# A change to a kernel

A Trainium2 kernel in raw Bass. Each change is traced through the code before it is run; then its result is given, and at the end why.

## The inputs

From the reference program:

~~~python
kernel_name = 'mk_seq_preln_d1_jaxref_r8_e315f4'
~~~

The reference program's inputs, by name, type and shape:

~~~text
L0_attn_x: float32 [1, 2048, 128]
L0_attn_W_in: float32 [576, 128]
L0_attn_dw_weight: float32 [256, 4]
L0_attn_dw_bias: float32 [256]
L0_attn_W_bc: float32 [4096, 256]
L0_attn_W_out: float32 [128, 256]
L0_attn_skip: float32 [256]
L0_attn_A_log: float32 [32, 32]
L0_attn_dt_bias: float32 [32]
L0_ffn_W1: float32 [512, 128]
L0_ffn_b1: float32 [512]
L0_ffn_W2: float32 [128, 512]
L0_ffn_b2: float32 [128]
L0_ffn_scale: float32 []
~~~

## The kernel

This version passes the check below. Parts that the changes do not touch are left out, as marked.

~~~python
from contextlib import ExitStack
import numpy as np
import concourse.bass as bass
from concourse import mybir
F32 = mybir.dt.float32
BF16 = mybir.dt.bfloat16
ALU = mybir.AluOpType
ACT = mybir.ActivationFunctionType
P = 128
T = 2048
DM = 128
DI = 256
NH = 32
NS = 32
DH = DI // NH
KC = 4
FF = 512
L = 32
TB = 256
NB = T // TB
CH = TB // L
G = NH // 4
GC = G * CH
HG = GC // 2
TT = T // P
NQ = 4
U = G * TB
LN_EPS = 1e-5
NORM_EPS = 1e-8
DT_MIN, DT_MAX, K_MAX = 1e-4, 0.1, 0.5
FG = 4
FT = T // FG
def mixer_kernel(nc, a):
    with ExitStack() as ctx:
        def sb(name, shape, dt=F32):
            return ctx.enter_context(nc.sbuf_tensor(name, shape, dt))
        def sem(name):
            return ctx.enter_context(nc.semaphore(name))
# ... lines 39 to 58 left out
        x4 = sb("x4", [P, TB])
        xt = sb("xt", [P, 2, DM])
        raw = sb("raw", [P, NQ, GC, L])
        x4b = sb("x4b", [3 * NH, TB], BF16)
        rt = sb("rt", [P, TB])
        rt3_all = sb("rt3", [P, NQ, TB], BF16)
        rt3 = rt3_all[0:3 * NH]
# ... lines 66 to 68 left out
        alpha = sb("alpha", [P, GC, L])
        rec_t = sb("rec_t", [P, 2, 2, HG])
        Z = sb("Z", [P, 2, GC, L + 1])
        S = sb("S", [P, 2, GC, L + 1])
        E = sb("E", [P, 2, GC, L])
        C = sb("C", [P, 2, GC, L])
        VR = sb("VR", [P, 2, TB + KC - 1])
        V = sb("V", [P, 2, TB])
        GS = sb("GS", [P, 2, TB])
        YG = sb("YG", [P, 2, TB])
        carry = sb("carry", [P, 2, G, DH])
        ub = sb("ub", [P, GC, L])
        vb = sb("vb", [P, 2, 2, G, 4 * DH])
        VT = YG[:, :, :].rearrange("p a (c l) -> p a c l", l=L)
        psi_end = rt3_all[:, 0:2, :].rearrange("p q t -> p (q t)").bitcast(F32).rearrange(
            "p (i k g c) -> p i k g c", i=2, k=2, g=G)
        rt_hi = VR[:, 0, KC - 1:].bitcast(BF16)[:, 0:TB]
        rt_mid = VR[:, 0, KC - 1:].bitcast(BF16)[:, TB:2 * TB]
        rt_lo = VR[:, 1, KC - 1:].bitcast(BF16)[:, 0:TB]
        raw_flat = raw[:, :].rearrange("p q a l -> p q (a l)")
        kraw = [raw_flat[:, 1, 512 * gh:512 * gh + 512].rearrange("p (a m) -> p a m", m=4 * DH) for gh in range(2)]
        st_t, st_z, st_s = (raw_flat[:, 1, 1024 + 128 * i:1152 + 128 * i].rearrange(
            "p (k g d) -> p k g d", k=2, g=G) for i in range(3))
        conv = raw_flat[:, 1, 1408:1920].rearrange("p (h t) -> p h t", h=2)
        kin = raw_flat[:, 2, 0:1024].rearrange("p (c k g d) -> p c k g d", c=CH, k=2, g=G)
        hist = raw_flat[:, 3, 0:1024].rearrange("p (c k g d) -> p c k g d", c=CH, k=2, g=G)
        st = [carry] + [hist[:, c] for c in range(1, CH)] + [carry]
        GM = raw[:, 0]
        ET = raw[:, 2:4]
        sq = C[:, 0].rearrange("p a b -> p (a b)").rearrange("p (k c) -> p k c", k=2)
        xT4 = raw[:, 0].rearrange("p a b -> p (a b)")
        xres = raw[:, 2].rearrange("p a b -> p (a b)")
        xsplit = [raw[:, 1].rearrange("p a b -> p (a b)").bitcast(BF16)[:, T * k:T * k + T] for k in range(2)]
        xsplit.append(raw[:, 3].rearrange("p a b -> p (a b)").bitcast(BF16)[:, 0:T])
        xin = E[:, 0].rearrange("p a b -> p (a b)").rearrange("p (i d) -> p i d", d=DM)
        par = C[:, :].rearrange("p a b c -> p (a b c)")[:, 0:TT * 4 * NH].rearrange("p (i k h) -> p i k h", k=4, h=NH)
        tmpf = C[:, :].rearrange("p a b c -> p (a b c)")[:, 2048:4096].rearrange("p (k i h) -> p k i h", k=4, h=NH)
        wv = w_bc[:, :, :].rearrange("p a b -> p (a b)")
        w1 = wv[:, 0:FF]
# ... lines 108 to 116 left out
        ps = ctx.enter_context(nc.psum_tensor("ps", [P, 8, 512], F32))
        psf = ps[:, :, :].rearrange("p b c -> p (b c)")
        def slot(gh):
            return psf[:, 1024 * gh:1024 * gh + 1024]
        def slot3(gh):
            return slot(gh).rearrange("p (a l) -> p a l", l=L)
        w_loaded = sem("w_loaded")
# ... lines 124 to 130 left out
        x4_ready = sem("x4_ready")
# ... lines 132 to 137 left out
        coef_used = sem("coef_used")
# ... lines 139 to 144 left out
        tail_ready = sem("tail_ready")
# ... lines 146 to 150 left out
        nrm_mm = sem("nrm_mm")
        root = sem("root")
        rt_step = sem("rt_step")
        rt3_ready = sem("rt3_ready")
        r_mm = sem("r_mm")
        normed = sem("normed")
# ... lines 157 to 168 left out
        st_step = sem("st_step")
        st_ready = sem("st_ready")
        vb_ready = sem("vb_ready")
        y_mm = sem("y_mm")
# ... lines 173 to 175 left out
        ffn_w = sem("ffn_w")
        lt_moved = sem("lt_moved")
        fv = sem("fv")
        fa = sem("fa")
        fp = sem("fp")
        h_mm = sem("h_mm")
        h_ready = sem("h_ready")
        o_mm = sem("o_mm")
        o_step = sem("o_step")
        stored = sem("stored")
        REC = 2 * 2 * L
        EC = 22
        RT = 7
        PRO_XN = 2 * TT + 2 + 1
        PRO_EXP = 2 * TT + 2 + TT + 3
        PRO_PAR = PRO_EXP + 21
        PRO_SPLIT = PRO_PAR + 4
        PRO_ACT = 1 + 4 + 3 + 4
        FV_XN = 4 + TT
        block = ctx.enter_context(nc.Block())
        loads = [(w_in, a["w_in"]), (coef, a["sel"]), (a_ch, a["A_ch"]), (band, a["band"]), (ident, a["ident"]),
                 (causal, a["causal"]), (conv_w, a["conv_w"]), (conv_b, a["conv_b"]), (skip, a["skip"]),
                 (w_out, a["w_out"])]
        NLOAD = len(loads) + 7
        @block.sync
        def _(sp):
            sp.dma_start(xin, a["x"].rearrange("(i p) d -> p i d", p=P)).then_inc(x_loaded, 16)
            for dst, src in loads:
                full = dst[:, :] if len(dst.shape) == 2 else dst[:, :, :]
                sp.dma_start(full, src).then_inc(w_loaded, 16)
            sp.dma_start(dt_bias[:, :], a["dt_bias"].partition_broadcast(P)).then_inc(w_loaded, 16)
            for r in range(0, P, NH):
# ... lines 208 to 210 left out
            xtiles = a["x"].rearrange("(b i p) d -> b p i d", i=2, p=P)
            x4_dram = a["x4"]
            sp.wait_ge(pro_act, PRO_ACT)
            sp.dma_start(x4_dram, xT4).then_inc(x4_stored, 16)
            sp.wait_ge(x4_stored, 16)
            x4_blocks = x4_dram.rearrange("p (b t) -> b p t", t=TB)
            for k in range(3):
                if k == 0:
                    sp.wait_ge(pro, PRO_SPLIT)
                sp.dma_start(a["x4b"][NH * k:NH * k + NH, :], xsplit[k][0:NH, :]).then_inc(x4_stored, 16)
            sp.wait_ge(x4_stored, 64)
            x4b_blocks = a["x4b"].rearrange("p (b t) -> b p t", t=TB)
            def block_rows(b):
                sp.dma_start(x4[:, :], x4_blocks[b]).then_inc(x4_ready, 16)
                sp.dma_start(x4b[:, :], x4b_blocks[b]).then_inc(x4_ready, 16)
                sp.wait_ge(x_loaded, 16)
                sp.wait_ge(x1_ready, b + 1)
                sp.dma_start(xt[:, :, :], xtiles[b]).then_inc(xt_loaded, 16)
            def scale_rows(b):
                sp.wait_ge(st_ready, 16 * b + 1)
                for k, part in enumerate((rt_hi, rt_mid, rt_lo)):
                    sp.wait_ge(rt_step, RT * b + (4, 6, 7)[k])
                    for q in range(NQ):
                        sp.dma_start(rt3[NH * k:NH * k + NH, q, :],
                                     part[NH * q:NH * q + NH, :]).then_inc(rt3_ready, 16)
            block_rows(0)
            scale_rows(0)
            with sp.Fori(1, NB) as b:
                sp.wait_ge(x4_stored, 64)
                sp.wait_ge(coef_used, 10 * b)
                block_rows(b)
                scale_rows(b)
            sp.wait_ge(w_mm, 8 * NB)
            sp.dma_start(w1, a["w1"]).then_inc(ffn_w, 16)
            sp.dma_start(w2, a["w2"]).then_inc(ffn_w, 16)
            sp.dma_start(b2b, a["b2"].partition_broadcast(P)).then_inc(ffn_w, 16)
            sp.dma_start(b1, a["b1"]).then_inc(ffn_w, 16)
            sp.dma_start(scale, a["scale"].partition_broadcast(P)).then_inc(ffn_w, 16)
            sp.wait_ge(fv, FV_XN)
            sp.dma_start(lt[0:1, :].rearrange("o (t d) -> o t d", d=DM), xn2[1:17, 0, :]).then_inc(lt_moved, 16)
            yd = a["y"].rearrange("(i p) d -> p i d", p=P)
            for f in range(FG):
                sp.wait_ge(o_step, 2 * (f + 1))
                sp.dma_start(yd[:, 4 * f:4 * f + 4, :], yout[:, 4 * f:4 * f + 4, :]).then_inc(stored, 16)
            sp.wait_ge(stored, 16 * FG)
        @block.tensor
        def _(pe):
            def d_rows(b):
                pe.wait_ge(x4_ready, 32 * b + 32)
                pe.wait_ge(normed, 8 * b)
                for gh in range(2):
                    for g4 in range(4):
                        g = 4 * gh + g4
                        mm = pe.matmul(slot(gh)[:, TB * g4:TB * g4 + TB], coef[:, P * g:P * g + P], x4[:, :],
                                       start=True, stop=True)
                    mm.then_inc(coef_mm, 1)
            def dt_rows(b):
                for gh in range(2):
                    pe.wait_ge(d_out, 2 * b + gh + 1)
                    for g4 in range(4):
                        g = 4 * gh + g4
                        mm = pe.matmul(slot(gh)[:, TB * g4:TB * g4 + TB], sel3[:, P * g:P * g + P], x4b[:, :],
                                       start=True, stop=True)
                    mm.then_inc(coef_mm, 1)
            def value_gate(b):
                pe.wait_ge(gm_ready, 8 * b)
                for k in range(2):
                    for half in range(2):
                        col = DI * k + P * half
                        mm = pe.matmul(ps[:, 6 + k, TB * half:TB * half + TB], w_in[:, col:col + P],
                                       xnT[:, bass.ts(b, TB)], start=True, stop=True)
                    mm.then_inc(val_mm, 1)
            def bc_products(b):
                def sums(k):
                    q, gh = k // 2, k % 2
                    pe.wait_ge(sq_ready, 8 * b + k + 1)
                    for g4 in range(4):
                        g = 4 * gh + g4
                        mm = pe.matmul(ps[32 * q:32 * q + 32, 4, 0:TB], band[:, 28 - 4 * g:60 - 4 * g],
                                       sq[:, k % 2, TB * g4:TB * g4 + TB], start=(g == 0), stop=(g == G - 1))
                    mm.then_inc(nrm_mm, 1)
                pe.wait_ge(v_ready, 2 * b + 2)
                pe.wait_ge(coef_used, 10 * b + 10)
                pe.wait_ge(yg_step, 3 * b)
                for k in range(8):
                    q, gh = k // 2, k % 2
                    if k >= 2:
                        pe.wait_ge(raw_ready, 8 * b + k - 1)
                    for g4 in range(4):
                        col = (q * G + 4 * gh + g4) * P
                        for half in range(2):
                            mm = pe.matmul(slot(gh)[:, TB * g4:TB * g4 + TB], w_bc[:, half, col:col + P],
                                           V[:, half, :], start=(half == 0), stop=(half == 1))
                    mm.then_inc(w_mm, 1)
                    if k >= 1:
                        sums(k - 1)
                sums(7)
            def scales(b):
                pe.wait_ge(raw_ready, 8 * b + 8)
                pe.wait_ge(rt3_ready, 192 * (b + 1))
                for k in range(8):
                    gh, q = k // 4, k % 4
                    if k >= 2:
                        pe.wait_ge(normed, 8 * b + k - 1)
                    for g4 in range(4):
                        g = 4 * gh + g4
                        mm = pe.matmul(slot(k % 2)[:, TB * g4:TB * g4 + TB], sel3[:, P * g:P * g + P], rt3[:, q, :],
                                       start=True, stop=True)
                    mm.then_inc(r_mm, 1)
            def scores(b, gh):
                pe.wait_ge(ec, EC * b + 11 * gh + 11)
                pe.wait_ge(ec_pool, 6 * b + 3 * gh + 3)
                pe.wait_ge(kraw_ready, 2 * b + gh + 1)
                if gh == 0:
                    pe.wait_ge(x1_ready, b + 1)
                    pe.wait_ge(vr_ready, b + 1)
                    pe.wait_ge(gate_ready, b + 1)
                else:
                    pe.wait_ge(gm_ready, 8 * b + 4)
                pe.sem_inc(begun, 1)
                for m in range(HG // 4):
                    for r in range(4):
                        for comp in range(2):
                            for j in range(4):
                                bank = (j + r) % 4
                                gc = HG * gh + (HG // 4) * bank + m
                                rows = slice(32 * j, 32 * j + 32)
                                mm = pe.matmul(ps[rows, 4 + bank, L * m:L * m + L], E[rows, comp, gc, :],
                                               C[rows, comp, gc, :], start=(comp == 0), stop=(comp == 1))
                mm.then_inc(g_mm, 1)
            def chunk_inputs(b, gh):
                pe.wait_ge(et_ready, 4 * b + 2 * gh + 2)
                pe.wait_ge(ub_ready, 32 * b + 32)
                if gh == 0:
                    pe.wait_ge(root, b + 1)
                else:
                    pe.wait_ge(gm_ready, 8 * b + 4)
                pe.sem_inc(begun, 1)
                for c in range(CH):
                    for comp in range(2):
                        for g4 in range(4):
                            gc = (4 * gh + g4) * CH + c
                            col = 4 * DH * (2 * c + comp)
                            mm = pe.matmul(ps[32 * g4:32 * g4 + 32, 4, col:col + 4 * DH], ET[:, comp, gc, :],
                                           ub[:, gc, :], start=True, stop=True)
                mm.then_inc(k_mm, 1)
            def outputs(b):
                pe.wait_ge(gm_ready, 8 * b + 8)
                for c in range(CH):
                    pe.wait_ge(vb_ready, 32 * b + 4 * c + 5)
                    for g in range(G):
                        gc = g * CH + c
                        out = ps[32 * (g % 4):32 * (g % 4) + 32, 4, (g // 4) * TB + c * L:(g // 4) * TB + c * L + L]
                        pe.matmul(out, ub[:, gc, :], GM[:, gc, :], start=True, stop=False)
                        pe.matmul(out, vb[:, c % 2, 0, g, :], C[:, 0, gc, :], start=False, stop=False)
                        mm = pe.matmul(out, vb[:, c % 2, 1, g, :], C[:, 1, gc, :], start=False, stop=True)
                    mm.then_inc(y_mm, 1)
                pe.wait_ge(yg_step, 3 * b + 3)
                for i in range(2):
                    for half in range(2):
                        mm = pe.matmul(ps[:, 5, DM * i:DM * i + DM], YG[:, half, P * i:P * i + P], w_out[:, half, :],
                                       start=(half == 0), stop=(half == 1))
                mm.then_inc(out_mm, 1)
# ... lines 374 to 382 left out
            pe.wait_ge(pro, PRO_PAR)
            for i in range(TT):
                mm = pe.transpose(psf[:, P * i:P * i + P], par[:, i].rearrange("p k h -> p (k h)"), ident[:, :])
            mm.then_inc(pro_pe, 1)
            pe.wait_ge(pro_act, PRO_ACT)
            d_rows(0)
            dt_rows(0)
            value_gate(0)
            bc_products(0)
            scales(0)
            with pe.Fori(1, NB) as b:
                chunk_inputs(b - 1, 0)
                d_rows(b)
                scores(b - 1, 0)
                chunk_inputs(b - 1, 1)
                dt_rows(b)
                scores(b - 1, 1)
                value_gate(b)
                outputs(b - 1)
                bc_products(b)
                scales(b)
            for gh in range(2):
                chunk_inputs(NB - 1, gh)
                scores(NB - 1, gh)
            outputs(NB - 1)
            for i in range(TT):
                pe.wait_ge(fv, 4 + i + 1)
                pe.transpose(psf[:, DM * i:DM * i + DM], xn2[:, i, :], ident[:, :]).then_inc(fp, 1)
            pe.wait_ge(lt_moved, 16)
            pe.wait_ge(x1_ready, NB + 1)
            def token(t, lo=0, n=DM, step=1):
                return lt[0:1, (t - 1) * DM + lo:(t - 1) * DM + lo + (n - 1) * step + 1:step]
# ... lines 415 to 421 left out
            def hidden(f):
                for hb in range(4):
                    pe.wait_ge(fa, f + 2)
                    pe.wait_ge(fv, FV_XN + 3)
                    k = 4 * f + hb
                    if k >= 2:
                        pe.wait_ge(h_ready, k - 1)
                    pe.matmul(ps[:, 6 + k % 2, :], w1[:, P * hb:P * hb + P], xn2T[:, FT * f:FT * f + FT],
                              start=True, stop=True).then_inc(h_mm, 1)
            def back(f):
                pe.wait_ge(h_ready, 4 * f + 4)
                if f >= 2:
                    pe.wait_ge(o_step, 2 * f - 3)
                for i in range(4):
                    for hb in range(4):
                        mm = pe.matmul(ps[:, 4 + f % 2, DM * i:DM * i + DM], hT[:, f % 2, hb, P * i:P * i + P],
                                       w2[:, hb, :], start=(hb == 0), stop=(hb == 3))
                mm.then_inc(o_mm, 1)
# ... lines 440 to 445 left out
        def _(act):
            def d_copies(b):
                for gh in range(2):
                    act.wait_ge(coef_mm, 4 * b + gh + 1)
                    if gh == 0:
                        act.wait_ge(rec_a, REC * b)
                    act.activation(bt[:, HG * gh:HG * gh + HG, 1:], slot3(gh), ACT.Copy).then_inc(d_out, 1)
            def inverse_products(b):
                act.wait_ge(pd_ready, b + 1)
                act.activation(bt[:, :, 1:], pd[:, :, 1:], ACT.Ln).then_inc(ln_ready, 1)
                act.wait_ge(ln_ready, b + 1)
                act.activation(pi[:, :, 1:], bt[:, :, 1:], ACT.Exp, scale=-1.0).then_inc(pi_ready, 1)
            def values(b, gh, j):
                if gh == 0 and j == 0:
                    act.wait_ge(ub_zero, 1)
                    act.wait_ge(vt_ready, b + 1)
                for g4 in range(4):
                    gc = (4 * gh + g4) * CH
                    act.activation(ub[32 * j:32 * j + 32, gc:gc + CH, DH * j:DH * j + DH],
                                   VT[32 * g4:32 * g4 + 32, gh, :, DH * j:DH * j + DH],
                                   ACT.Copy).then_inc(ub_ready, 1)
            def front(b):
                act.wait_ge(val_mm, 2 * b + 1)
                act.wait_ge(rt3_ready, 192 * b)
                act.wait_ge(tail_ready, b + 1)
                act.activation(VR[:, :, KC - 1:], ps[:, 6, :].rearrange("p (h t) -> p h t", h=2),
                               ACT.Copy).then_inc(vr_ready, 1)
                act.wait_ge(conv_step, 8 * b + 8)
                act.wait_ge(yg_step, 3 * b)
                for half in range(2):
                    act.activation(V[:, half, :], conv[:, half, :], ACT.Silu,
                                   bias=conv_b[:, half:half + 1]).then_inc(v_ready, 1)
                act.wait_ge(val_mm, 2 * b + 2)
                act.activation(GS[:, :, :], ps[:, 7, :].rearrange("p (h t) -> p h t", h=2),
                               ACT.Silu).then_inc(gate_ready, 1)
                for k in range(8):
                    q, gh = k // 2, k % 2
                    act.wait_ge(w_mm, 8 * b + k + 1)
                    if k >= 2:
                        act.wait_ge(nrm_mm, 8 * b + k - 1)
                    if k == 2:
                        act.wait_ge(st_ready, 16 * b + 1)
                    act.activation(sq[:, k % 2, :], slot(gh), ACT.Square).then_inc(sq_ready, 1)
                    act.activation(raw[:, q, HG * gh:HG * gh + HG, :], slot3(gh), ACT.Copy).then_inc(raw_ready, 1)
                    values(b, k // 4, k % 4)
                act.wait_ge(nrm_mm, 8 * b + 8)
                act.activation(rt[:, :], ps[:, 4, 0:TB], ACT.Sqrt).then_inc(root, 1)
            def input_copy(b, gh):
                act.wait_ge(k_mm, 2 * b + gh + 1)
                act.wait_ge(ec, EC * b + 11 * gh + 11)
                act.activation(kraw[gh], ps[:, 4, :].rearrange("p (a m) -> p a m", m=4 * DH),
                               ACT.Copy).then_inc(kraw_ready, 1)
            def input_moves(b, gh):
                act.wait_ge(kraw_ready, 2 * b + gh + 1)
                for j in range(4):
                    for g4 in range(4):
                        act.activation(kin[32 * j:32 * j + 32, :, :, 4 * gh + g4, :].rearrange("p c k d -> p (c k) d"),
                                       kraw[gh][32 * g4:32 * g4 + 32, :, DH * j:DH * j + DH],
                                       ACT.Copy).then_inc(kin_ready, 1)
            def spread_states(b):
                for c in range(CH):
                    act.wait_ge(st_ready, 16 * b + 2 * c + 1)
                    if c >= 2:
                        act.wait_ge(y_mm, 8 * b + c - 1)
                    for j in range(4):
                        rows = slice(32 * j, 32 * j + 32)
                        act.activation(vb[rows, c % 2, :, :, DH * j:DH * j + DH], st[c][rows],
                                       ACT.Copy).then_inc(vb_ready, 1)
            act.wait_ge(pro, 2 * TT + 1)
            act.activation(ln_rstd[:, :], ln_mv[:, :, 1], ACT.Sqrt).then_inc(pro_act, 1)
            for k in range(4):
                act.wait_ge(pro_pe, 4 * k + 4)
                act.activation(xnT[:, 512 * k:512 * k + 512], ps[:, k, :], ACT.Copy).then_inc(pro_act, 1)
            act.wait_ge(w_loaded, 16 * NLOAD)
            act.wait_ge(pro, PRO_EXP)
# ... lines 521 to 524 left out
            for k in range(4):
                act.activation(xT4[:, 512 * k:512 * k + 512], ps[:, k, :], ACT.Copy).then_inc(pro_act, 1)
            d_copies(0)
            inverse_products(0)
# ... lines 529 to 541 left out
            act.wait_ge(fv, 2)
            act.activation(ln_rstd[:, :], ln_mv[:, :, 1], ACT.Sqrt).then_inc(fa, 1)
            for k in range(FG):
                act.wait_ge(fp, 4 * k + 4)
                act.activation(xn2T[:, 512 * k:512 * k + 512], ps[:, k, :], ACT.Copy).then_inc(fa, 1)
            for k in range(4 * FG):
                f, hb = k // 4, k % 4
# ... lines 549 to 554 left out
        def _(pool):
            def sums(b, gh):
                r = slice(HG * gh, HG * gh + HG)
                pool.wait_ge(ec, EC * b + 11 * gh + 4)
                pool.tensor_tensor(E[:, 1, r], C[:, 0, r], E[:, 1, r], ALU.subtract).then_inc(ec_pool, 1)
                pool.wait_ge(ec, EC * b + 11 * gh + 6)
                pool.tensor_tensor(E[:, 0, r], E[:, 0, r], C[:, 1, r], ALU.subtract).then_inc(ec_pool, 1)
                pool.wait_ge(ec, EC * b + 11 * gh + 9)
                pool.tensor_tensor(C[:, 0, r], C[:, 0, r], raw[:, 0, r], ALU.add).then_inc(ec_pool, 1)
            def states(b):
                pool.wait_ge(kin_ready, 32 * b + 32)
                pool.wait_ge(psi_ready, 2 * b + 2)
                for c in range(CH):
                    pool.wait_ge(st_ready, 16 * b + 2 * c + 1)
                    pool.tensor_tensor(st_t[:, :], st[c][:, :], kin[:, c], ALU.add).then_inc(st_step, 1)
                    pool.wait_ge(st_step, 24 * b + 3 * c + 1)
                    for i, dst in enumerate((st_z, st_s)):
# ... lines 572 to 575 left out
                    for i, src in enumerate((st_z, st_s)):
                        pool.wait_ge(st_step, 24 * b + 3 * c + 2 + i)
                        pool.tensor_tensor(st[c + 1][:, i], src[:, 0], src[:, 1], ALU.add).then_inc(st_ready, 1)
            pool.memset(ub[:, :, :], 0.0).then_inc(ub_zero, 1)
            pool.memset(bt[:, :, 0:1], 0.0).then_inc(zeroed, 1)
            pool.memset(VR[:, :, 0:KC - 1], 0.0).then_inc(zeroed, 1)
            pool.memset(carry[:, :], 0.0).then_inc(st_ready, 1)
            pool.memset(vb[:, :], 0.0).then_inc(vb_ready, 1)
            pool.memset(Z[:, 0, :, 0:1], 1.0).then_inc(zeroed, 1)
# ... lines 585 to 598 left out
        def _(dve):
            def input_moves(b):
                dve.wait_ge(kraw_ready, 2 * b + 2)
                for j in range(4):
                    for g4 in range(4):
                        dve.tensor_copy(kin[32 * j:32 * j + 32, :, :, 4 + g4, :].rearrange("p c k d -> p (c k) d"),
                                        kraw[1][32 * g4:32 * g4 + 32, :, DH * j:DH * j + DH]).then_inc(kin_ready, 1)
            def coefficients(b, moves=lambda b: None):
                dve.wait_ge(d_out, 2 * b + 2)
                dve.tensor_tensor_scan(pd[:, :, :].rearrange("p a l -> p (a l)"), bt[:, :, :].rearrange("p a l -> p (a l)"),
                                       one[:, 0:1].broadcast_to([P, GC * (L + 1)]), 1.0, ALU.mult, ALU.max
                                       ).then_inc(pd_ready, 1)
                dve.wait_ge(pd_ready, b + 1)
                for g in range(G):
                    r = slice(CH * g, CH * g + CH)
                    if g % 4 == 0:
                        dve.wait_ge(coef_mm, 4 * b + 3 + g // 4)
                    dve.scalar_tensor_tensor(out=alpha[:, r], in0=slot3(g // 4)[:, CH * (g % 4):CH * (g % 4) + CH],
                                             scalar=a_ch[:, g:g + 1], in1=pd[:, r, 0:L], op0=ALU.mult,
                                             op1=ALU.mult).then_inc(coef_used, 1)
                moves(b)
                dve.wait_ge(pi_ready, b + 1)
                dve.tensor_tensor(bt[:, :, 1:], pd[:, :, 1:], pi[:, :, 1:], ALU.mult).then_inc(newton, 1)
                dve.wait_ge(newton, 2 * b + 1)
                dve.scalar_tensor_tensor(out=pi[:, :, 1:], in0=bt[:, :, 1:], scalar=2.0, in1=pi[:, :, 1:],
                                         op0=ALU.subtract, op1=ALU.mult, reverse0=True).then_inc(newton, 1)
                dve.wait_ge(newton, 2 * b + 2)
                for gh in range(2):
                    r = slice(HG * gh, HG * gh + HG)
                    dve.tensor_tensor(bt[:, r, 1:], slot3(gh), pi[:, r, 1:], ALU.mult).then_inc(coef_used, 1)
            def recursion(b, between):
                dve.wait_ge(coef_used, 10 * b + 10)
                for k in range(L):
                    if k in between:
                        between[k](b)
                    for i, (coefs, src, dst) in enumerate(((alpha[:, :, k], S[:, :, :, k], Z),
                                                           (bt[:, :, k + 1], Z[:, :, :, k + 1], S))):
                        n = 4 * k + 2 * i
                        for gh in range(2):
                            r = slice(HG * gh, HG * gh + HG)
                            if n:
                                dve.wait_ge(rec_a, REC * b + n - 2 + gh + 1)
                            m = coefs[:, r].unsqueeze(1).broadcast_to([P, 2, HG])
                            dve.tensor_tensor(rec_t[:, gh], m, src[:, :, r], ALU.mult).then_inc(rec_m, 1)
                        for gh in range(2):
                            r = slice(HG * gh, HG * gh + HG)
                            dve.wait_ge(rec_m, REC * b + n + gh + 1)
                            dve.tensor_tensor(dst[:, :, r, k + 1], dst[:, :, r, k], rec_t[:, gh],
                                              ALU.add if i else ALU.subtract).then_inc(rec_a, 1)
            def convolution(b):
                dve.wait_ge(vr_ready, b + 1)
                for half in range(2):
                    dve.tensor_scalar(conv[:, half, :], VR[:, half, 0:TB], conv_w[:, half, 0:1], None,
                                      ALU.mult).then_inc(conv_step, 1)
                for k in range(1, KC):
                    for half in range(2):
                        dve.wait_ge(conv_step, 8 * b + 2 * (k - 1) + half + 1)
                        dve.scalar_tensor_tensor(out=conv[:, half, :], in0=VR[:, half, k:k + TB],
                                                 scalar=conv_w[:, half, k:k + 1], in1=conv[:, half, :],
                                                 op0=ALU.mult, op1=ALU.add).then_inc(conv_step, 1)
                dve.wait_ge(conv_step, 8 * b + 8)
                dve.tensor_copy(VR[:, :, 0:KC - 1], VR[:, :, TB:]).then_inc(tail_ready, 1)
            def turn_values(b):
                dve.wait_ge(v_ready, 2 * b + 2)
                dve.transpose(VT[:, :].rearrange("p a b c -> p (a b c)"),
                              V[:, :, :].rearrange("p a b -> p (a b)")).then_inc(vt_ready, 1)
            def row_scales(b):
                dve.wait_ge(root, b + 1)
                dve.wait_ge(x4_ready, 32 * b + 32)
                n = RT * b
                dve.tensor_scalar(rt[:, :], rt[:, :], NORM_EPS, None, ALU.add).then_inc(rt_step, 1)
                dve.wait_ge(rt_step, n + 1)
                dve.reciprocal(rt[:, :], rt[:, :]).then_inc(rt_step, 1)
                dve.wait_ge(rt_step, n + 2)
                dve.tensor_tensor(rt[0:64, :], rt[0:64, :], x4[0:64, :], ALU.mult).then_inc(rt_step, 1)
                dve.wait_ge(rt_step, n + 3)
                dve.wait_ge(tail_ready, b + 2)
                dve.tensor_copy(rt_hi, rt[:, :]).then_inc(rt_step, 1)
                dve.wait_ge(rt_step, n + 4)
                dve.tensor_tensor(rt[:, :], rt[:, :], rt_hi, ALU.subtract).then_inc(rt_step, 1)
                dve.wait_ge(rt_step, n + 5)
                dve.tensor_copy(rt_mid, rt[:, :]).then_inc(rt_step, 1)
                dve.wait_ge(rt_step, n + 6)
                dve.tensor_tensor(rt_lo, rt[:, :], rt_mid, ALU.subtract).then_inc(rt_step, 1)
            def chunk_operands(b, gh):
                r = slice(HG * gh, HG * gh + HG)
                for q in range(4):
                    dve.wait_ge(r_mm, 8 * b + 4 * gh + q + 1)
                    dve.tensor_tensor(raw[:, q, r], raw[:, q, r], slot3(q % 2), ALU.mult).then_inc(normed, 1)
                n, m = EC * b + 11 * gh, 6 * b + 3 * gh
                def step(out, x, y, op=ALU.mult, after=0):
                    if after:
                        dve.wait_ge(ec, n + after)
                    dve.tensor_tensor(out, x, y, op).then_inc(ec, 1)
                bz, bx, cz, cx = (raw[:, q, r] for q in range(4))
                p, q_, s_r, s_w = Z[:, 0, r, 1:], Z[:, 1, r, 1:], S[:, 0, r], S[:, 1, r]
                if gh == 0:
                    dve.wait_ge(rec_a, REC * b + REC)
                dve.wait_ge(normed, 8 * b + 4 * gh + 4)
                step(bz, bz, pd[:, r, 0:L])
                step(cz, cz, pi[:, r, 1:])
                step(C[:, 0, r], bx, p)
                step(E[:, 1, r], bz, s_r[:, :, 0:L], after=1)
                step(C[:, 1, r], bx, q_)
                step(E[:, 0, r], bz, s_w[:, :, 0:L])
                step(raw[:, 0, r], cx, s_r[:, :, 1:], after=6)
                step(raw[:, 1, r], cx, s_w[:, :, 1:])
                dve.wait_ge(ec_pool, m + 1)
                step(C[:, 0, r], cz, p, after=2)
                dve.wait_ge(ec_pool, m + 2)
                step(C[:, 1, r], cz, q_)
                for comp in (1, 0):
                    dve.wait_ge(ec, n + 10)
                    dve.transpose(ET[:, comp, r].rearrange("p a l -> p (a l)"),
                                  E[:, comp, r].rearrange("p a l -> p (a l)")).then_inc(et_ready, 1)
                step(C[:, 1, r], C[:, 1, r], raw[:, 1, r], ALU.add, after=10)
                if gh == 1:
                    dve.wait_ge(st_ready, 16 * b + 1)
                    pe2 = psi_end[:, :].rearrange("p i k g c -> p i k (g c)")
                    dve.tensor_tensor(pe2[:, 0], Z[:, :, :, L], pi[:, :, L].unsqueeze(1).broadcast_to([P, 2, GC]),
                                      ALU.mult).then_inc(psi_ready, 1)
                    dve.tensor_copy(pe2[:, 1], S[:, :, :, L]).then_inc(psi_ready, 1)
            def mask_scores(b, gh):
                dve.wait_ge(g_mm, 2 * b + gh + 1)
                for i in range(4):
                    gc = HG * gh + 8 * i
                    dve.tensor_tensor(GM[:, gc:gc + 8, :], ps[:, 4 + i, 0:256].rearrange("p (a l) -> p a l", l=L),
                                      causal[:, :].unsqueeze(1).broadcast_to([P, 8, L]), ALU.mult).then_inc(gm_ready, 1)
            def gated(b):
                dve.wait_ge(y_mm, 8 * b + 8)
                for half in range(2):
                    dve.scalar_tensor_tensor(out=YG[:, half, :], in0=V[:, half, :], scalar=skip[:, half:half + 1],
                                             in1=ps[:, 4, TB * half:TB * half + TB], op0=ALU.mult,
                                             op1=ALU.add).then_inc(yg_step, 1)
                dve.wait_ge(yg_step, 3 * b + 2)
                dve.tensor_tensor(YG[:, :, :], YG[:, :, :], GS[:, :, :], ALU.mult).then_inc(yg_step, 1)
            def residual(b):
                dve.wait_ge(out_mm, b + 1)
                dve.wait_ge(xt_loaded, 16 * b + 16)
                dve.tensor_tensor(xnT[:, bass.ts(b, TB)], ps[:, 5, 0:TB], xt[:, :, :].rearrange("p i d -> p (i d)"),
                                  ALU.add).then_inc(x1_ready, 1)
            count = [0]
            def link(ins):
                count[0] += 1
                ins.then_inc(pro, 1)
                dve.wait_ge(pro, count[0])
# ... lines 745 to 755 left out
            for i in range(TT):
                dve.tensor_scalar(xin[:, i, :], xin[:, i, :], ln_mv[:, i, 0:1], ln_rstd[:, i:i + 1],
                                  ALU.subtract, ALU.mult).then_inc(pro, 1)
            count[0] += TT
            dve.wait_ge(w_loaded, 16 * NLOAD)
# ... lines 761 to 787 left out
            link(dve.tensor_tensor(w, w, dt, ALU.mult))
            link(dve.tensor_scalar(cc, w, K_MAX, 1.0, ALU.mult, ALU.add))
            dve.wait_ge(pro_act, 1 + 4 + 3)
            link(dve.tensor_copy(sel3[:, :], coef[0:96, :]))
            link(dve.memset(coef[0:64, :], 0.0))
            rows = slice(64, 96)
            link(dve.tensor_tensor(coef[rows, :].rearrange("p (h n) -> p h n", n=NS),
                                   coef[rows, :].rearrange("p (h n) -> p h n", n=NS),
                                   a_exp[rows, :].unsqueeze(1).broadcast_to([32, NH, NS]), ALU.mult))
            assert count[0] == PRO_PAR, (count[0], PRO_PAR)
            dve.wait_ge(pro_act, PRO_ACT)
            link(dve.tensor_copy(xsplit[0][0:NH, :], xT4[0:NH, :]))
            link(dve.tensor_tensor(xres[0:NH, :], xT4[0:NH, :], xsplit[0][0:NH, :], ALU.subtract))
            link(dve.tensor_copy(xsplit[1][0:NH, :], xres[0:NH, :]))
            link(dve.tensor_tensor(xsplit[2][0:NH, :], xres[0:NH, :], xsplit[1][0:NH, :], ALU.subtract))
            dve.wait_ge(zeroed, 7)
            dve.tensor_copy(VR[:, :, 0:KC - 1], VR[:, :, 0:KC - 1]).then_inc(tail_ready, 1)
            dve.sem_inc(x1_ready, 1)
            own = {9: convolution, 18: turn_values}
            last = {0: lambda b: mask_scores(b - 1, 1), 12: lambda b: gated(b - 1), 15: lambda b: residual(b - 1)}
            coefficients(0)
            recursion(0, own)
            row_scales(0)
            for gh in range(2):
                chunk_operands(0, gh)
            with dve.Fori(1, NB) as b:
                mask_scores(b - 1, 0)
                coefficients(b, lambda b: input_moves(b - 1))
                recursion(b, {**own, **last})
                row_scales(b)
                for gh in range(2):
                    chunk_operands(b, gh)
            mask_scores(NB - 1, 0)
            input_moves(NB - 1)
            mask_scores(NB - 1, 1)
            gated(NB - 1)
            residual(NB - 1)
            dve.wait_ge(x1_ready, NB + 1)
            for i in range(TT):
                ins = dve.bn_stats(ln_stats[:, i, :], x1[:, i, :])
                ins.then_inc(pro, 1)
            for i in range(TT):
                dve.wait_ge(pro, PRO_SPLIT + i + 1)
                dve.bn_aggr(ln_mv[:, i, :], ln_stats[:, i, :]).then_inc(pro, 1)
            dve.wait_ge(pro, PRO_SPLIT + 2 * TT)
            dve.tensor_scalar(ln_mv[:, :, 1], ln_mv[:, :, 1], LN_EPS, None, ALU.add).then_inc(fv, 2)
            dve.wait_ge(fa, 1)
            dve.reciprocal(ln_rstd[:, :], ln_rstd[:, :]).then_inc(fv, 2)
            dve.wait_ge(fv, 4)
            for i in range(TT):
                dve.tensor_scalar(xn2[:, i, :], x1[:, i, :], ln_mv[:, i, 0:1], ln_rstd[:, i:i + 1],
                                  ALU.subtract, ALU.mult).then_inc(fv, 1)
            dve.wait_ge(ffn_w, 16 * 5)
            dve.wait_ge(fp, TT + 1)
            dve.scalar_tensor_tensor(out=w1, in0=ps[:, 4, :], scalar=scale, in1=w1, op0=ALU.mult,
                                     op1=ALU.add).then_inc(fv, 1)
            dve.scalar_tensor_tensor(out=w2, in0=ps[:, 5, :].rearrange("p (b o) -> p b o", b=4), scalar=scale,
                                     in1=w2, op0=ALU.mult, op1=ALU.add).then_inc(fv, 1)
            dve.tensor_tensor(x1, x1, b2b.unsqueeze(1).broadcast_to([P, TT, DM]), ALU.add).then_inc(fv, 1)
            dve.wait_ge(fv, FV_XN + 3)
            for f in range(FG):
                dve.wait_ge(o_mm, f + 1)
                dve.tensor_tensor(yout[:, 4 * f:4 * f + 4, :], ps[:, 4 + f % 2, :].rearrange("p (i d) -> p i d", d=DM),
                                  x1[:, 4 * f:4 * f + 4, :], ALU.add).then_inc(o_step, 2)
_SHAPES = {"x": (T, DM), "w_in": (DM, 2 * DI + 2 * NH), "w_bc": (2, P, NQ * NH * NS), "w_out": (P, 2, DM),
           "conv_w": (P, 2, KC), "conv_b": (P, 2), "skip": (P, 2), "dt_bias": (NH,), "A_log": (NH, NS), "A_ch": (P, G),
           "w1": (DM, FF), "w2": (P, 4, DM), "b1": (P, 4), "b2": (DM,), "scale": (1,),
           "sel": (P, NH * NS), "band": (P, 60), "ident": (P, P), "causal": (P, L)}
def kernel(**inputs):
# ... lines 857 to 863 left out
    def halves(v):
        return v.reshape((2, P) + v.shape[1:]).swapaxes(0, 1)
    rows = _np.arange(P)
# ... lines 867 to 882 left out
    for name, shape in _SHAPES.items():
# ... lines 884 to 886 left out
        args[name] = nc.dram_tensor(f"in_{name}", shape, F32, kind="ExternalInput").ap()
    args["x4"] = nc.dram_tensor("x4_scratch", (P, T), F32, kind="Internal").ap()
    args["x4b"] = nc.dram_tensor("x4b_scratch", (3 * NH, T), BF16, kind="Internal").ap()
    args["y"] = nc.dram_tensor("out_y", (T, DM), F32, kind="ExternalOutput").ap()
# ... lines 891 to 894 left out
~~~

## The check

Each version is built for the chip and then run in the instruction-level simulator with its race detector on. The run must end, and the outputs must be finite and agree with the reference within bounds. A version can fail by a data race, a semaphore race, a deadlock, NaN or inf, wrong values, a read of memory that it has not written, or a refusal by the build. The simulator fills memory that was never written with NaN and refuses most reads of bytes that still belong to an earlier tile.

## Change 1, to the kernel above

~~~diff
--- before.py
+++ after.py
@@ -84,7 +84,6 @@
             "p (i k g c) -> p i k g c", i=2, k=2, g=G)
         rt_hi = VR[:, 0, KC - 1:].bitcast(BF16)[:, 0:TB]
         rt_mid = VR[:, 0, KC - 1:].bitcast(BF16)[:, TB:2 * TB]
-        rt_lo = VR[:, 1, KC - 1:].bitcast(BF16)[:, 0:TB]
         raw_flat = raw[:, :].rearrange("p q a l -> p q (a l)")
         kraw = [raw_flat[:, 1, 512 * gh:512 * gh + 512].rearrange("p (a m) -> p a m", m=4 * DH) for gh in range(2)]
         st_t, st_z, st_s = (raw_flat[:, 1, 1024 + 128 * i:1152 + 128 * i].rearrange(
@@ -185,7 +184,8 @@
         stored = sem("stored")
         REC = 2 * 2 * L
         EC = 22
-        RT = 7
+        RT = 15
+        ORDER = ((0, 0), (1, 0), (0, 1), (1, 1), (2, 0), (3, 0), (2, 1), (3, 1))
         PRO_XN = 2 * TT + 2 + 1
         PRO_EXP = 2 * TT + 2 + TT + 3
         PRO_PAR = PRO_EXP + 21
@@ -226,20 +226,11 @@
                 sp.wait_ge(x_loaded, 16)
                 sp.wait_ge(x1_ready, b + 1)
                 sp.dma_start(xt[:, :, :], xtiles[b]).then_inc(xt_loaded, 16)
-            def scale_rows(b):
-                sp.wait_ge(st_ready, 16 * b + 1)
-                for k, part in enumerate((rt_hi, rt_mid, rt_lo)):
-                    sp.wait_ge(rt_step, RT * b + (4, 6, 7)[k])
-                    for q in range(NQ):
-                        sp.dma_start(rt3[NH * k:NH * k + NH, q, :],
-                                     part[NH * q:NH * q + NH, :]).then_inc(rt3_ready, 16)
             block_rows(0)
-            scale_rows(0)
             with sp.Fori(1, NB) as b:
                 sp.wait_ge(x4_stored, 64)
-                sp.wait_ge(coef_used, 10 * b)
+                sp.wait_ge(rt_step, RT * b)
                 block_rows(b)
-                scale_rows(b)
             sp.wait_ge(w_mm, 8 * NB)
             sp.dma_start(w1, a["w1"]).then_inc(ffn_w, 16)
             sp.dma_start(w2, a["w2"]).then_inc(ffn_w, 16)
@@ -307,9 +298,10 @@
                 sums(7)
             def scales(b):
                 pe.wait_ge(raw_ready, 8 * b + 8)
-                pe.wait_ge(rt3_ready, 192 * (b + 1))
-                for k in range(8):
-                    gh, q = k // 4, k % 4
+                for k, (q, gh) in enumerate(ORDER):
+                    if k in (0, 4):
+                        pe.wait_ge(rt3_ready, 8 * b + k + 4)
+                        pe.wait_ge(rt_step, RT * b + (8 if k == 0 else RT))
                     if k >= 2:
                         pe.wait_ge(normed, 8 * b + k - 1)
                     for g4 in range(4):
@@ -342,7 +334,7 @@
                 pe.wait_ge(et_ready, 4 * b + 2 * gh + 2)
                 pe.wait_ge(ub_ready, 32 * b + 32)
                 if gh == 0:
-                    pe.wait_ge(root, b + 1)
+                    pe.wait_ge(root, 2 * b + 2)
                 else:
                     pe.wait_ge(gm_ready, 8 * b + 4)
                 pe.sem_inc(begun, 1)
@@ -392,10 +384,10 @@
             scales(0)
             with pe.Fori(1, NB) as b:
                 chunk_inputs(b - 1, 0)
+                scores(b - 1, 0)
                 d_rows(b)
-                scores(b - 1, 0)
+                dt_rows(b)
                 chunk_inputs(b - 1, 1)
-                dt_rows(b)
                 scores(b - 1, 1)
                 value_gate(b)
                 outputs(b - 1)
@@ -466,7 +458,6 @@
                                    ACT.Copy).then_inc(ub_ready, 1)
             def front(b):
                 act.wait_ge(val_mm, 2 * b + 1)
-                act.wait_ge(rt3_ready, 192 * b)
                 act.wait_ge(tail_ready, b + 1)
                 act.activation(VR[:, :, KC - 1:], ps[:, 6, :].rearrange("p (h t) -> p h t", h=2),
                                ACT.Copy).then_inc(vr_ready, 1)
@@ -488,8 +479,22 @@
                     act.activation(sq[:, k % 2, :], slot(gh), ACT.Square).then_inc(sq_ready, 1)
                     act.activation(raw[:, q, HG * gh:HG * gh + HG, :], slot3(gh), ACT.Copy).then_inc(raw_ready, 1)
                     values(b, k // 4, k % 4)
-                act.wait_ge(nrm_mm, 8 * b + 8)
-                act.activation(rt[:, :], ps[:, 4, 0:TB], ACT.Sqrt).then_inc(root, 1)
+                    if k == 4:
+                        roots(b, 0)
+                    if k == 6:
+                        scale_moves(b, 0)
+                roots(b, 1)
+                scale_moves(b, 1)
+            def roots(b, part):
+                act.wait_ge(nrm_mm, 8 * b + 4 * part + 4)
+                rows = slice(64 * part, 64 * part + 64)
+                act.activation(rt[rows, :], ps[rows, 4, 0:TB], ACT.Sqrt).then_inc(root, 1)
+            def scale_moves(b, part):
+                for k, src in enumerate((rt_hi, rt_mid)):
+                    act.wait_ge(rt_step, RT * b + 8 * part + (4, 6)[k] - part)
+                    for q in (2 * part, 2 * part + 1):
+                        act.activation(rt3[NH * k:NH * k + NH, q, :], src[NH * q:NH * q + NH, :],
+                                       ACT.Copy).then_inc(rt3_ready, 1)
             def input_copy(b, gh):
                 act.wait_ge(k_mm, 2 * b + gh + 1)
                 act.wait_ge(ec, EC * b + 11 * gh + 11)
@@ -662,29 +667,39 @@
                 dve.wait_ge(v_ready, 2 * b + 2)
                 dve.transpose(VT[:, :].rearrange("p a b c -> p (a b c)"),
                               V[:, :, :].rearrange("p a b -> p (a b)")).then_inc(vt_ready, 1)
-            def row_scales(b):
-                dve.wait_ge(root, b + 1)
-                dve.wait_ge(x4_ready, 32 * b + 32)
-                n = RT * b
-                dve.tensor_scalar(rt[:, :], rt[:, :], NORM_EPS, None, ALU.add).then_inc(rt_step, 1)
+            def row_scales(b, part):
+                dve.wait_ge(root, 2 * b + part + 1)
+                rows = slice(64 * part, 64 * part + 64)
+                n = RT * b + 8 * part
+                dve.tensor_scalar(rt[rows, :], rt[rows, :], NORM_EPS, None, ALU.add).then_inc(rt_step, 1)
                 dve.wait_ge(rt_step, n + 1)
-                dve.reciprocal(rt[:, :], rt[:, :]).then_inc(rt_step, 1)
+                dve.reciprocal(rt[rows, :], rt[rows, :]).then_inc(rt_step, 1)
                 dve.wait_ge(rt_step, n + 2)
-                dve.tensor_tensor(rt[0:64, :], rt[0:64, :], x4[0:64, :], ALU.mult).then_inc(rt_step, 1)
+                if part == 0:
+                    dve.wait_ge(x4_ready, 32 * b + 32)
+                    dve.tensor_tensor(rt[rows, :], rt[rows, :], x4[rows, :], ALU.mult).then_inc(rt_step, 1)
+                    dve.wait_ge(rt_step, n + 3)
+                    dve.wait_ge(tail_ready, b + 2)
+                    dve.wait_ge(st_ready, 16 * b + 1)
+                n += 3 - part
+                dve.tensor_copy(rt_hi[rows], rt[rows, :]).then_inc(rt_step, 1)
+                dve.wait_ge(rt_step, n + 1)
+                dve.tensor_tensor(rt[rows, :], rt[rows, :], rt_hi[rows], ALU.subtract).then_inc(rt_step, 1)
+                dve.wait_ge(rt_step, n + 2)
+                dve.tensor_copy(rt_mid[rows], rt[rows, :]).then_inc(rt_step, 1)
                 dve.wait_ge(rt_step, n + 3)
-                dve.wait_ge(tail_ready, b + 2)
-                dve.tensor_copy(rt_hi, rt[:, :]).then_inc(rt_step, 1)
-                dve.wait_ge(rt_step, n + 4)
-                dve.tensor_tensor(rt[:, :], rt[:, :], rt_hi, ALU.subtract).then_inc(rt_step, 1)
-                dve.wait_ge(rt_step, n + 5)
-                dve.tensor_copy(rt_mid, rt[:, :]).then_inc(rt_step, 1)
-                dve.wait_ge(rt_step, n + 6)
-                dve.tensor_tensor(rt_lo, rt[:, :], rt_mid, ALU.subtract).then_inc(rt_step, 1)
+                for q in (2 * part, 2 * part + 1):
+                    qr = slice(NH * q, NH * q + NH)
+                    dve.tensor_tensor(rt3[2 * NH:3 * NH, q, :], rt[qr, :], rt_mid[qr], ALU.subtract).then_inc(rt_step, 1)
+            def normed_slots(b, k0, k1):
+                for k in range(k0, k1):
+                    q, gh = ORDER[k]
+                    r = slice(HG * gh, HG * gh + HG)
+                    dve.wait_ge(r_mm, 8 * b + k + 1)
+                    dve.tensor_tensor(raw[:, q, r], raw[:, q, r], slot3(k % 2), ALU.mult).then_inc(normed, 1)
             def chunk_operands(b, gh):
                 r = slice(HG * gh, HG * gh + HG)
-                for q in range(4):
-                    dve.wait_ge(r_mm, 8 * b + 4 * gh + q + 1)
-                    dve.tensor_tensor(raw[:, q, r], raw[:, q, r], slot3(q % 2), ALU.mult).then_inc(normed, 1)
+                normed_slots(b, 4 + 2 * gh, 6 + 2 * gh)
                 n, m = EC * b + 11 * gh, 6 * b + 3 * gh
                 def step(out, x, y, op=ALU.mult, after=0):
                     if after:
@@ -694,7 +709,7 @@
                 p, q_, s_r, s_w = Z[:, 0, r, 1:], Z[:, 1, r, 1:], S[:, 0, r], S[:, 1, r]
                 if gh == 0:
                     dve.wait_ge(rec_a, REC * b + REC)
-                dve.wait_ge(normed, 8 * b + 4 * gh + 4)
+                dve.wait_ge(normed, 8 * b + 2 * gh + 6)
                 step(bz, bz, pd[:, r, 0:L])
                 step(cz, cz, pi[:, r, 1:])
                 step(C[:, 0, r], bx, p)
@@ -803,18 +818,20 @@
             dve.wait_ge(zeroed, 7)
             dve.tensor_copy(VR[:, :, 0:KC - 1], VR[:, :, 0:KC - 1]).then_inc(tail_ready, 1)
             dve.sem_inc(x1_ready, 1)
-            own = {9: convolution, 18: turn_values}
+            own = {9: convolution, 18: turn_values, 29: lambda b: row_scales(b, 0)}
             last = {0: lambda b: mask_scores(b - 1, 1), 12: lambda b: gated(b - 1), 15: lambda b: residual(b - 1)}
             coefficients(0)
             recursion(0, own)
-            row_scales(0)
+            row_scales(0, 1)
+            normed_slots(0, 0, 4)
             for gh in range(2):
                 chunk_operands(0, gh)
             with dve.Fori(1, NB) as b:
                 mask_scores(b - 1, 0)
                 coefficients(b, lambda b: input_moves(b - 1))
                 recursion(b, {**own, **last})
-                row_scales(b)
+                row_scales(b, 1)
+                normed_slots(b, 0, 4)
                 for gh in range(2):
                     chunk_operands(b, gh)
             mask_scores(NB - 1, 0)
~~~

### Trace

1. Hunks in order.
- `rt_lo` is dropped.
- `RT` becomes 15, and `ORDER` lists (q, gh) pairs.
- SP loses `scale_rows`. Its block wait becomes `rt_step >= RT*b` instead of `coef_used >= 10*b`.
- PE `scales` follows ORDER, with waits on `rt3_ready` and `rt_step` at k = 0 and 4.
- `chunk_inputs` waits for `root >= 2b+2`.
- PE runs scores(b-1,0) before d_rows(b), and dt_rows(b) before chunk_inputs(b-1,1).
- ACT `front` loses its `rt3_ready` wait, and gains `roots` and `scale_moves`.
- DVE `row_scales` is split in two parts and writes the third part straight into rt3. `normed_slots` is new, and part 0 runs at recursion step 29.

2. Counts of `rt_step`. Part 0 gives add 1, reciprocal 2, x4 product 3, rt_hi 4, subtract 5, rt_mid 6, two third-part writes 7 and 8. Part 1 gives 9, 10, rt_hi 11, subtract 12, rt_mid 13, then 14 and 15. In the code `n += 3 - part` gives base 3 and base 10, so the waits are 4, 5, 6 and 11, 12, 13. `scale_moves` waits for `8*part + (4, 6)[k] - part`, that is 4 and 6, then 11 and 13. PE waits for 8 and 15. For b=3 all shift by 45, and for b=7 by 105. They agree.

3. Counts of `rt3_ready` and `root`. Each `scale_moves` makes 2 sources x 2 q = 4 increments, so 8 per block. PE waits for 8b+4 and 8b+8, and no DMA increments it any more. `root` rises by 2 a block: DVE waits for 2b+part+1, and chunk_inputs(b) for 2b+2. For b=7 that is 16, the final value.

4. ORDER against slots. k=0..3 are (0,0),(1,0),(0,1),(1,1); k=4,5 are (2,0),(3,0); k=6,7 are (2,1),(3,1). PE writes `slot(k % 2)` and DVE reads `slot3(k % 2)` after `r_mm >= 8b+k+1`. PE reuses a slot after `normed >= 8b+k-1`. chunk_operands(b,0) consumes 4,5 and waits for normed 8b+6; gh=1 takes 6,7 and waits for 8b+8. Each half has all four q multiplied before use: q 0 and 1 of both halves come from `normed_slots(b, 0, 4)`.

5. Can the roots read unfinished sums, or collide in bank 4? `roots(b,0)` waits for `nrm_mm >= 8b+4`, which is sums(3), so rows 0:64 hold closed q=0 and q=1 sums. PE may then be writing sums(4) to rows 64:96 of bank 4 while ACT reads rows 0:64. The Trainium skill's PSUM page puts the conflict at bank x 32-partition quadrant and measures different quadrants of one bank as clean. It also says `start` clears only the quadrants written. The rows differ, so no conflict.

6. Does ACT stop at k=4 or k=6? sums(3) is issued after the k=4 matmuls. These need raw_ready 8b+3, and sums(3) needs sq_ready 8b+4; ACT has given both before `roots(b,0)`. At k=6 `scale_moves(b,0)` needs rt_step 15b+6 from DVE at recursion step 29. DVE gets there through convolution (9), turn_values (18, needs V) and row_scales, whose wait `root >= 2b+1` was met at k=4. Its `tail_ready >= b+2` comes from step 9: block 0 has the initial 1 plus one. Its `st_ready >= 16b+1` is 1 from the carry memset for b=0. For later b it is the pool's states(b-1), which need kin, and `moves(b)` issues the DVE share before the recursion. No cycle.

7. rt3 shares bytes with psi_end (q 0:2). The pool's reads of psi_end(b-1) end before st_ready 16b+1, which DVE awaits before rt_hi. The DVE third-part writes follow, and the ACT writes follow rt_step 15b+4. Part 1 touches q 2,3 only and comes later. The next psi_end write is in chunk_operands(b,1), after r_mm 8b+8, so PE has read rt3 whole and had waited for every rt3 writer. Closed both ways.

8. VR after the removed `rt3_ready` wait. Does front(b+1) overwrite rt_hi or rt_mid too early? It waits for `val_mm >= 2(b+1)+1`. PE issues value_gate(b+1) after scales(b), which waited for rt3_ready 8b+8 and rt_step 15(b+1). Both the ACT reads and the DVE third-part reads of rt_mid are complete. The rt_hi write over VR follows the tail copy through `tail_ready >= b+2`.

9. rt itself. roots(b,0) writes rows 0:64 after nrm_mm of block b, hence after scales(b-1) had waited for all of block b-1's rt_step. Row halves are disjoint within a block. The DVE two-input instructions use the same start rows (0, 64, or 32q), so the quadrants agree. Output at row 64 from row 32q is a shift like that in `input_moves`, and the output is bf16 in SBUF.

10. x4 and x4b reload. SP waits for rt_step 15b, whose last step comes after coefficients(b-1) saw coef_mm 4(b-1)+4 and after the x4 product. Both PE reads and the DVE read are done. block_rows issues x4 and x4b before its `x1_ready >= b+1` wait, so d_rows(b) is not held by residual(b-1). Removing scale_rows also removes SP's delay before the tail loads. w1 lies in w_bc and is guarded by w_mm 64; where w2, b2b, b1 and scale lie is left out.

11. PE order at b=1. chunk_inputs(0,0) uses bank 4. scores(0,0) needs kraw_ready 1, x1_ready 1, vr_ready 1 and gate_ready 1, none of which depends on d_rows(1). DVE mask_scores(0,0) needs g_mm 1, now earlier. d_rows(1) needs normed 8 and dt_rows(1) needs d_out 3 and 4. chunk_inputs(0,1) needs gm_ready 4. DVE then needs coef_mm 7 and 8 and, in `moves`, kraw_ready 2. Banks 0-3 and 4-7 stay separate. The middle and last trips repeat this.

12. The ACT partner of that order is in left-out lines 529-541. input_copy(b-1,0) must stand before d_copies(b), and input_copy(b-1,1) after it; the old PE order would accept other placements. No printed line waits on `begun`. No printed line shows a conflict, so neither is held as a fault.

13. Names and neighbours. `roots` and `scale_moves` are defined before `front` is first called. `rt_lo` has no remaining printed use. In recursion, step 29 touches only rt, VR, x4 and rt3, while Z, S, rec_t, alpha and bt stay untouched. The 29 key does not collide with keys 0, 12, 15 of `last`.

14. Weighing. Counters, aliases and slot reuse close. The riskiest new access is the next block's VR write over rt_hi and rt_mid without its old wait, closed by `act.wait_ge(val_mm, 2 * b + 1)` behind PE's `rt_step` wait at k=4. The residual risk is a deadlock from the unseen ACT order, or a stricter bank rule in step 5. The forecast is a pass.

Verdict before the run: it passes the check (chance of passing: 82 in 100).

### Result

The version passed the check.

## Why change 1 passed

A near version failed with a data race:

~~~text
RaceCondition: Single-core race (core 0)
READ(x4) without proper synchronization with prior op WRITE(x4) that updates x4_ready to 48, but this READ only waited on x4_ready >= 32. The prior op is SDMA packets on HWDGE queue of SP (qSPDynamicHW) engines 0,1,2,3,4,5,6,7,8,9,10,11,12,13,14,15 (#25 on engine 0).
Prior Instruction I-96 :  SP DMACopy out=[dt.float32@x4_set:[[256, 128], [1, 256]], R64[SP_bcreg0_lo:SP_bcreg0_hi]] in=[dt.float32@x4_scratch_set:R[SP_tmp_94][[2048, 128], [1, 256]], R64[SP_bcreg0_lo:SP_bcreg0_hi]] queue=qSPDynamicHW mode=Copy oob_is_err=True cce_op=AluOpType.bypass single_packet=False ant_dge_precooked=True  update:S[x4_ready]+=16
[cut]
~~~

From that version to this one:

~~~diff
--- before.py
+++ after.py
@@ -230,5 +230,5 @@
             with sp.Fori(1, NB) as b:
                 sp.wait_ge(x4_stored, 64)
-                sp.wait_ge(coef_used, 10 * b)
+                sp.wait_ge(rt_step, RT * b)
                 block_rows(b)
             sp.wait_ge(w_mm, 8 * NB)
~~~

The easiest place to break was the reload of `x4`. SP refills this single buffer in `block_rows(b)`, while `row_scales(b-1, 0)` on DVE still has to multiply `rt` by it. The old kernel waited only for `coef_used >= 10*b` at this point. Its SP queue, however, had already passed `scale_rows(b-1)`, whose waits reach `rt_step` 7(b-1)+4 and beyond, after the product at step 3. The change deletes `scale_rows`, so that cover goes.

In the near version `coef_used` reaches 10 at the end of `coefficients(0)`, before `recursion(0)`. The DVE product runs at recursion step 29. SP can therefore start block 1's `x4` DMA first. The message fits: I-96 writes `x4` and takes `x4_ready` to 48, while the read waited only for 32. It does not print the reader; likely it is `dve.tensor_tensor(rt[rows, :], rt[rows, :], x4[rows, :], ALU.mult)` behind `dve.wait_ge(x4_ready, 32 * b + 32)`.

The passing version has `sp.wait_ge(rt_step, RT * b)`. At b=1 this needs 15, the last increment of block 0, and the product is increment 3. The same wait covers the PE reads of `x4` and `x4b`, because DVE saw `coef_mm` 4 first. The deciding rule, that a refill must wait for the buffer's last reader, comes from the code and the message.

The trace in hindsight. The forecast was right. Step 10 decided it: it tied the new `rt_step` wait to both the PE reads and the x4 product. It did not say that the old wait would now race, and step 14 ranked the VR overwrite as riskier; the near run broke at `x4`. The recount agrees: 15 `rt_step` and 8 `rt3_ready` increments a block, `root` 16 at the end. Step 12, on the ACT order, rested on left-out lines, as did step 13's claim about where `front` is first called; the pass settles both for this build and simulator. The bank 4 quadrant sharing in step 5 passed the simulator; on the chip it rests on the PSUM page and is not run.

To carry over. When a change deletes waits from a DMA queue that refills a single-buffered operand, check that the refill's remaining wait counts an increment at or after the buffer's last reader on every engine.
